# A change to a kernel

A Trainium2 kernel in raw Bass. Each change is traced through the code before it is run; then its result is given, and at the end why.

## The inputs

The reference program's inputs, by name, type and shape:

~~~text
x: float32 [50000, 128]
src: int32 [25000]
dst: int32 [25000]
edge_attr_128: float32 [25000, 128]
edge_type_8: int32 [25000]
edge_weight: float32 [25000]
L0_gnn_w1a: float32 [128, 64]
L0_gnn_b1a: float32 [64]
L0_gnn_w1b: float32 [64, 64]
L0_gnn_b1b: float32 [64]
L0_gnn_w2a: float32 [64, 256]
L0_gnn_b2a: float32 [256]
L0_gnn_w2b: float32 [256, 256]
L0_gnn_b2b: float32 [256]
L0_gnn_wl: float32 [256, 128]
L0_gnn_bl: float32 [128]
L1_gnn_bases: float32 [4, 128, 128]
L1_gnn_w_comp: float32 [8, 4]
L2_gnn_W: float32 [128, 128]
L2_gnn_bias: float32 [128]
L3_gnn_W: float32 [3, 128, 128]
L3_gnn_att_src: float32 [3, 128]
L3_gnn_att_dst: float32 [3, 128]
L3_gnn_W_e: float32 [3, 128, 128]
L3_gnn_att_edge: float32 [3, 128]
L3_gnn_bias: float32 [3, 128]
L3_gnn_ln_gamma: float32 [3, 128]
L3_gnn_ln_beta: float32 [3, 128]
~~~

## The kernel

This version passes the check below. Parts that the changes do not touch are left out, as marked.

~~~python
from contextlib import ExitStack
import numpy as np
import concourse.bass as bass
from concourse import mybir
F32 = mybir.dt.float32
I32 = mybir.dt.int32
BF16 = mybir.dt.bfloat16
ALU = mybir.AluOpType
ACT = mybir.ActivationFunctionType
AXX = mybir.AxisListType.X
N = 50000
E = 25000
D = 128
H = 64
CE = 127
G4 = 4
ROWP = 100
CHUNKS = 2 * ROWP
AG = CHUNKS // G4
SLOTS = 128 * CHUNKS
GN = 128 * G4
DG = -(-N // GN)
NPAD = DG * GN
XW = D + 4
RE = 2 * CE
EPS = 1e-5
FAR = 65535
BIG = 1e30
UN = 4
def steps(eng, count, lag, step, first=1):
    full = (count - 1) // UN
    for i in range(UN * first):
        step(i // UN, i % UN)
    with eng.Fori(first, full) as k:
        for u in range(UN):
            step(k, u)
    for i in range(full * UN, count + lag):
        step(i // UN, i % UN)
def live(k, u, lag, count):
    return not isinstance(k, int) or 0 <= UN * k + u - lag < count
def wait(eng, sem, value):
    if not isinstance(value, int) or value > 0:
        eng.wait_ge(sem, value)
class Chain:
    def __init__(self, eng, sem, per):
        self.eng, self.sem, self.per, self.j = eng, sem, per, per
# ... lines 47 to 53 left out
    def last(self, hold=None):
        if hold:
            hold(self.eng, (self.sem, self.n * self.per + self.j))
# ... lines 57 to 61 left out
class Net:
# ... lines 63 to 65 left out
    def scope(self, phase):
        ctx = ExitStack()
        nc = self.nc
        def sb(name, shape, dt=F32):
            return ctx.enter_context(nc.sbuf_tensor(f"{phase}_{name}", shape, dt))
# ... lines 71 to 73 left out
        def sem(name):
            sems.append(nc.alloc_semaphore(name=f"{phase}_{name}"))
            return sems[-1]
# ... lines 77 to 84 left out
        def sb(n, shape, dt=F32):
            return mem.enter_context(nc.sbuf_tensor(f"{name}_{n}", shape, dt))
# ... lines 87 to 89 left out
    def allocate(self, ctx):
        nc = self.nc
        self.begun = ctx.enter_context(nc.semaphore("begun"))
        def sb(name, shape, dt=F32):
            return ctx.enter_context(nc.sbuf_tensor(name, shape, dt))
        def dram(name, rows, width, dt=F32):
            return nc.dram_tensor(name, (rows, width), dt, kind="Internal").ap()
        self.ident = sb("ident", [128, 128])
        self.iota = sb("iota", [128, 128])
        self.msgs = sb("msgs", [128, CHUNKS, XW])
        self.slot_id = sb("slot_id", [128, CHUNKS], I32)
        self.q = sb("q", [128, CHUNKS])
        self.src_i = sb("src_i", [128, CHUNKS], I32)
        self.dst_i = sb("dst_i", [128, CHUNKS], I32)
        self.own_i = sb("own_i", [128, CHUNKS], I32)
# ... lines 105 to 110 stand in the diff
        self.dis = sb("dis", [128, CHUNKS])
        self.att_s = sb("att_s", [128, CHUNKS, 3])
        self.w_edge = sb("w_edge", [128, CHUNKS])
        self.w_self = sb("w_self", [128, CHUNKS])
# ... lines 115 to 137 left out
        self.t2 = dram("t_h1", SLOTS + NPAD, H)
        self.t3 = dram("t_x1", SLOTS + NPAD, D)
        self.t4 = dram("t_x2", SLOTS + 128, D)
        self.th = [dram(f"t_gat{l}", SLOTS + NPAD, XW) for l in range(3)]
        self.x3 = dram("t_x3", SLOTS + NPAD, D)
        self.xd = dram("t_xd", SLOTS, D)
        self.x2 = dram("t_x2s", SLOTS, D)
        self.flags = nc.dram_tensor("t_flags", (SLOTS,), BF16, kind="Internal").ap()
        self.where = dram("t_where", NPAD, 1, I32)
    def hold(self, eng, *waits):
        waits = [(sem, v if isinstance(v, int) else eng.to_reg(v)) for sem, v in waits]
        eng.wait_ge(self.begun, 1)
        for sem, value in waits:
            wait(eng, sem, value)
    def slots(self, t, k, u, lag=0):
        v = t[0:SLOTS, :].rearrange("(p c) f -> p c f", p=128)
        return v[:, bass.ds((UN * k + u - lag) * G4, G4), :]
    def nodes(self, t, k, u, lag=0, base=SLOTS):
        v = t[base:base + NPAD, :].rearrange("(g p j) f -> g p j f", p=128, j=G4)
        return v[bass.ds(UN * k + u - lag, 1), :, :, :].rearrange("g p j f -> p (g j) f")
    def weights_parts(self, sb, ps, sem):
# ... lines 159 to 166 left out
        loaded, ready, folded, turned, kept, made = (
            sem("w_loaded"), sem("ready"), sem("folded"), sem("w_turned"), sem("kept"), sem("made"))
        zeroed, stored, centred, columns = sem("zeroed"), sem("stored"), sem("centred"), sem("columns")
# ... lines 170 to 197 left out
        def store(sp):
            sp.wait_ge(zeroed, 1)
            sp.dma_start(self.t4[SLOTS:SLOTS + 128, :], spread[:, 3, :]).then_inc(stored, 16)
            sp.wait_ge(loaded, 16 * len(loads))
            sp.wait_ge(stored, 16)
        def fill(pool):
# ... lines 204 to 206 left out
            nc.gpsimd.memset(spread[:, 3, :], 0.0).then_inc(zeroed, 1)
            nc.gpsimd.memset(begin[:], 0.0).then_inc(self.begun, 1)
            pool.wait_ge(ready, 3)
            nc.gpsimd.affine_select(out=self.ident[:], in_=self.ident[:], compare_op=ALU.not_equal,
                                    fill=1.0, base=0, pattern=[[-1, 128]],
                                    channel_multiplier=1).then_inc(ready, 1)
# ... lines 213 to 269 left out
        def turn(pe):
# ... lines 271 to 276 left out
            nc.tensor.transpose(p_x[:, 3 * D:4 * D], wgr[:], self.ident[:]).then_inc(turned, 1)
# ... lines 278 to 294 left out
    def segments_parts(self, sb, ps, sem):
        nc, a = self.nc, self.a
        whole = E // RE
# ... lines 298 to 305 left out
        deg_tmp = sb("nodes", [128, NPAD // 128], I32)
# ... lines 307 to 309 left out
        loaded, cleared, told, v, turned, rows_done, gone = (
            sem("loaded"), sem("cleared"), sem("told"), sem("v"), sem("turned"), sem("rows_done"), sem("gone"))
# ... lines 312 to 324 left out
        def load(sp):
            sp.wait_ge(cleared, 4)
            for dst, src in dst_loads + other_loads:
                sp.dma_start(dst, src).then_inc(loaded, 16)
            sp.dma_start(wcomp[:], a["L1_gnn_w_comp"].rearrange("(o r) b -> o r b", o=1).to_broadcast([128, 8, 4])).then_inc(loaded, 16)
        def store(sp, zeroes):
# ... lines 331 to 342 stand in the diff
            nc.gpsimd.memset(raw[:].rearrange("p a b -> p (a b)"), 0).then_inc(cleared, 1)
            nc.gpsimd.memset(wr[:], 0.0).then_inc(cleared, 1)
            nc.gpsimd.memset(row[:].rearrange("p a b -> p (a b)"), 0.0).then_inc(cleared, 1)
        def tell(pool):
            nc.gpsimd.iota(halves(pos[:]), pattern=[[0, 2], [1, 128]], base=0, channel_multiplier=0,
                           allow_small_or_imprecise_dtypes=True).then_inc(told, 1)
            nc.gpsimd.iota(deg_tmp[:], pattern=[[1, NPAD // 128]], base=SLOTS,
                           channel_multiplier=NPAD // 128).then_inc(told, 1)
# ... lines 351 to 356 stand in the diff
        def find(dve):
            count = [0]
            def after(ins):
                count[0] += 1
# ... lines 361 to 367 stand in the diff
            at = lambda t: halves(t[:])[:, :, 1:128]
            nc.vector.tensor_tensor(at(start), cur, halves(dstf[:, 0:RE]), ALU.not_equal).then_inc(v, 1)
            nc.vector.tensor_tensor(at(self.end), cur, halves(dstf[:, 2:RE + 2]), ALU.not_equal).then_inc(v, 1)
            nc.vector.tensor_copy(halves(row[:, 0])[:, :, 1:128], halves(raw[:, 0])).then_inc(v, 1)
            nc.vector.tensor_scalar(halves(row[:, 1])[:, :, 1:128], cur, float(N - 1), None, ALU.min).then_inc(v, 1)
            nc.vector.tensor_copy(halves(row[:, 3])[:, :, 1:128], halves(wr[:])).then_inc(v, 1)
            nc.vector.tensor_copy(halves(row[:, 4])[:, :, 1:128], halves(raw[:, 1])).then_inc(v, 1)
            count[0] += 6
            dve.wait_ge(v, count[0])
            nc.vector.tensor_scalar(self.notend[:], self.end[:], -1.0, 1.0, ALU.mult, ALU.add).then_inc(v, 1)
            nc.vector.tensor_scalar(self.startneg[:], start[:], -BIG, None, ALU.mult).then_inc(v, 1)
            nc.vector.tensor_scalar(halves(row[:, 2])[:, :, 1:128], cur, float(-FAR), None, ALU.add).then_inc(v, 1)
            nc.vector.tensor_tensor(tmp[:], self.end[:], pos[:], ALU.mult).then_inc(v, 1)
            count[0] += 4
            dve.wait_ge(v, count[0])
# ... lines 383 to 403 left out
            dve.wait_ge(turned, 1)
            both = lambda t: t.rearrange("q (p j) -> q j p", j=2)
            of = lambda n: p[n][:, 0:CHUNKS].rearrange("q (j p) -> q j p", j=2)
            nc.vector.tensor_copy(both(self.src_i[:]), of(0)).then_inc(v, 1)
            nc.vector.tensor_copy(both(self.dst_i[:]), of(1)).then_inc(v, 1)
            nc.vector.tensor_copy(both(self.own_i[:]), of(2)).then_inc(v, 1)
            nc.vector.tensor_copy(both(wcol[:]), of(3)).then_inc(v, 1)
            nc.vector.tensor_copy(both(ty[:]), of(4)).then_inc(v, 1)
            nc.vector.tensor_copy(both(self.q[:]), of(5)).then_inc(v, 1)
            nc.vector.tensor_copy(self.flag_rows[:].rearrange("o a b -> o (a b)"), p[6][0:1, 0:2 * ROWP]).then_inc(v, 1)
# ... lines 414 to 420 stand in the diff
            for n in range(6):
                for j in range(2):
                    nc.tensor.transpose(p[n][:, j * ROWP:(j + 1) * ROWP], row[:, n, j * 128:(j + 1) * 128], idp)
            nc.tensor.transpose(p[6][0:1, 0:ROWP], self.preneg[:, 255:256], idp)
            nc.tensor.transpose(p[6][0:1, ROWP:2 * ROWP], self.open[:, 0:1], idp).then_inc(turned, 1)
# ... lines 426 to 428 left out
        ctx, sb, ps, sem = self.scope("st")
# ... lines 430 to 456 left out
    def gather_group(self, pool, k, u, count, idx, stage, staged, table, ring, width, arrived, freed, **bound):
        nc = self.nc
        def put(k, u):
            if not isinstance(k, int) or k > 0:
                pool.wait_ge(arrived[u], 16 * G4 * k)
            i = UN * k + u
            nc.gpsimd.tensor_copy(stage[:, u, :], idx[:, bass.ds(i * G4, G4)]).then_inc(staged, 1)
# ... lines 464 to 468 left out
        self.hold(pool, (staged, i + 1), *freed(k, u))
        for j in range(G4):
            nc.gpsimd.indirect_dma_start(
                out=ring[:, u, j, 0:width], out_offset=None, in_=table,
                in_offset=bass.IndirectOffsetOnAxis(ap=stage[:, u, j:j + 1], axis=0), **bound).then_inc(arrived[u], 16)
    def resident_gather(self, idx, table, width, arrived, chunks=range(CHUNKS), **bound):
        for c in chunks:
# ... lines 476 to 520 stand in the diff
        if part == 0:
            for j in range(G4):
                last = nc.vector.bn_stats(out=st[:, j, :], in_=rows(j))
            chain.put(last)
        elif part == 1:
            chain.last(self.hold)
# ... lines 527 to 538 left out
    def norm_apply(self, out, rows, rs, nb, tiles=range(G4)):
        for j in tiles:
            last = self.nc.scalar.activation(out[:, j, :], rows[:, j, :], ACT.Identity,
                                             bias=nb[:, j:j + 1], scale=rs[:, j:j + 1])
# ... lines 543 to 549 stand in the diff
            x = sb("x", [128, UN, G4, D])
            xt = sb("xt", [D, GN]); ha = sb("ha", [D, GN // 2]); ht = sb("ht", [D, GN // 2]); hh = sb("hh", [D, 2, 2, GN])
            h1 = sb("h1", [128, 2, G4, H])
            r = sb("r", [128, 2, G4, D]); x1 = sb("x1", [128, 2, G4, D]); v = sb("v", [128, 2, G4, D])
            x3 = sb("x3", [128, 2, G4, D]); x3t = sb("x3t", [D, GN]); h0 = sb("h0", [128, 2, G4, XW])
# ... lines 555 to 561 left out
            arrived = [sem(f"arrived{u}") for u in range(UN)]
            out2, out3, outx, outh = ([sem(f"{n}{u}") for u in range(2)] for n in ("out2_", "out3_", "outx_", "outh_"))
            names = ("pe_xt", "act_xt", "pe_a", "act_a", "pe_b", "act_b", "pe_h1", "dve_h1", "pe_c", "act_c",
                     "pe_o", "dve_r", "dve_inv", "act_rs", "dve_nb", "act_x1", "dve_v", "dve_inv2", "act_rs2",
                     "dve_nb2", "act_x3", "pe_x3t", "act_x3t", "pe_h0", "dve_h0", "link1", "link2", "cleared")
            s = {n: sem(n) for n in names}
            last_rows = (N - (DG - 1) * GN) // G4
            @block.sync
            def _(sp):
                sp.wait_ge(s["cleared"], 1)
                def step(k, u):
                    i = UN * k + u
                    if live(k, u, 0, DG):
                        wait(sp, s["dve_r"], i - UN + 1)
                        if isinstance(i, int) and i == DG - 1:
                            sp.dma_start(x[0:last_rows, u], a["x"][(DG - 1) * GN:N, :].rearrange("(p j) f -> p j f", j=G4)).then_inc(arrived[u], 16)
                        else:
                            t = a["x"][0:(DG - 1) * GN, :].rearrange("(g p j) f -> g p j f", p=128, j=G4)
                            sp.dma_start(x[:, u], t[bass.ds(i, 1)].rearrange("g p j f -> p (g j) f")).then_inc(arrived[u], 16)
                    for lag, done, table, rows, sems in ((2, "dve_h1", self.t2, h1, out2), (5, "act_x1", self.t3, x1, out3),
                                                         (7, "act_x3", self.x3, x3, outx), (9, "dve_h0", self.th[0], h0, outh)):
                        if live(k, u, lag, DG):
                            w = (u - lag) % 2
                            sp.wait_ge(s[done], i - lag + 1)
                            sp.dma_start(self.nodes(table, k, u, lag), rows[:, w]).then_inc(sems[w], 16)
                steps(sp, DG, 9, step, 3)
                for o in (out2, out3, outx, outh):
                    self.all_stored(sp, o, DG)
# ... lines 590 to 597 stand in the diff
                    i = UN * k + u
                    def folded(tiles):
                        if live(k, u, 2, DG):
                            if tiles[0] == 0:
                                pe.wait_ge(s["act_c"], i - 1)
                                wait(pe, s["dve_r"], i - 2)
# ... lines 604 to 617 left out
                    if live(k, u, 1, DG):
                        self.hold(pe, (s["act_a"], i), (s["dve_h1"], i - 1))
                        nc.tensor.matmul(p_b[:, 0:256], self.w1b2[:], ha[:], start=True, stop=True).then_inc(s["pe_b"], 1)
                    if live(k, u, 0, DG):
                        pe.wait_ge(arrived[u], 16 * (k + 1))
# ... lines 623 to 633 left out
                    if live(k, u, 0, DG):
                        pe.wait_ge(s["act_xt"], i + 1)
                        wait(pe, s["act_a"], i)
                        for b in range(2):
                            m = nc.tensor.matmul(p_a[b * H:(b + 1) * H, 0:256], self.w1a[:], xt[:, b * 256:(b + 1) * 256], start=True, stop=True)
                        m.then_inc(s["pe_a"], 1)
# ... lines 640 to 652 left out
            def _(act):
                def step(k, u):
# ... lines 655 to 663 left out
                    if live(k, u, 1, DG):
                        act.wait_ge(s["pe_b"], i)
                        wait(act, s["pe_c"], i - 1)
                        wait(act, s["pe_h1"], i - 1)
                        nc.scalar.activation(ht[:], p_b[:, 0:256], ACT.Relu, bias=self.b1b2[:]).then_inc(s["act_b"], 1)
                    if live(k, u, 0, DG):
                        act.wait_ge(s["pe_xt"], i + 1)
                        wait(act, s["pe_a"], i)
# ... lines 672 to 704 left out
            def _(dve):
                link1 = Chain(dve, s["link1"], 7)
                link2 = Chain(dve, s["link2"], 3)
                def step(k, u):
# ... lines 709 to 735 left out
                    if live(k, u, 3, DG):
# ... lines 737 to 739 left out
                        nc.vector.tensor_tensor(r[:, w3 % 2].rearrange("p a b -> p (a b)"), p_o[:],
                                                x[:, w3].rearrange("p a b -> p (a b)"), ALU.add).then_inc(s["dve_r"], 1)
                    rows_out(0)
                    if live(k, u, 3, DG):
                        dve.wait_ge(s["dve_r"], i - 2)
# ... lines 745 to 776 left out
    def select_group(self, m, k, u, lag, weight=None, tiles=range(G4)):
# ... lines 778 to 795 left out
    def ring_gather(self, nc, pool, sb, sem, idx, table, width, ring, arrived, freeing, per, count=AG, **bound):
# ... lines 797 to 803 left out
    def stored(self, eng, sems, k, u, lag):
        n = UN * k + u - lag
        if len(sems) == UN:
            if not isinstance(n, int):
                eng.wait_ge(sems[(u - lag) % UN], 16 * (k + (u - lag) // UN))
            elif n >= UN:
                eng.wait_ge(sems[n % UN], 16 * (n // UN))
        elif not isinstance(n, int):
            eng.wait_ge(sems[(u - lag) % 2], 16 * (2 * k + (u - lag) // 2))
        elif n >= 2:
            eng.wait_ge(sems[n % 2], 16 * (n // 2))
    def stored_rows(self, eng, sem, times):
        wait(eng, sem, 16 * G4 * times)
    def all_stored(self, eng, sems, count):
        for w, sem in enumerate(sems):
            eng.wait_ge(sem, 16 * ((count + len(sems) - 1 - w) // len(sems)))
    def hidden(self, g):
        t = self.msgs[0:H].rearrange("p (g c) f -> p g (c f)", c=G4)
# ... lines 822 to 835 stand in the diff
            rows = sb("rows", [128, UN + 1, G4, D]); tr = sb("tr", [D, 2, GN]); et_c = sb("et_c", [128, CHUNKS, 3])
            pick = sb("pick", [128, 8, CHUNKS])
            tmp = pick[:, 0:3]; e4, sums = (xd[0:ROWP, 2 * n:2 * n + 2].rearrange("p a b c -> p (a b c)").rearrange("p (n k) -> p n k", n=4) for n in range(2))
# ... lines 839 to 865 stand in the diff
                        wait(sp, s["pe_e"], i - UN + 1)
                        if isinstance(i, int) and i == 0:
                            sp.wait_ge(s["blank"], 2)
                            sp.dma_start(rows[1:128, 0, 0, :], attr[0:CE, :]).then_inc(s["first_e"], 16)
                            sp.dma_start(rows[:, 0, 1:G4, :], bass.AP(tensor=attr.tensor, offset=(CE - 1) * D,
                                                                      ap=[[D, 128], [CE * D, G4 - 1], [1, D]])).then_inc(arrivede[0], 16)
                        elif isinstance(i, int) and i == AG - 1:
                            sp.dma_start(rows[0:tail + 1, UN, 0, :], attr[i * G4 * CE - 1:E, :]).then_inc(s["last_e"], 16)
                        else:
                            v = bass.AP(tensor=attr.tensor, offset=(G4 * CE - 1) * D,
                                        ap=[[G4 * CE * D, AG - 2], [D, 128], [CE * D, G4], [1, D]])
                            sp.dma_start(rows[:, u], v[bass.ds(i - 1, 1)].rearrange("g p j f -> p (g j) f")).then_inc(arrivede[u], 16)
                    if live(k, u, 3, AG):
                        w = (u - 3) % 2
                        sp.wait_ge(s["dve_b"], i - 2)
                        sp.dma_start(self.slots(self.xd, k, u, 3), xb[:, w]).then_inc(outb[w], 16)
                    if live(k, u, 6, AG):
                        w = u % 2
                        sp.wait_ge(s["dve_h"], i - 5)
                        sp.dma_start(self.slots(self.t2, k, u, 6), h1[:, w]).then_inc(out2[w], 16)
                steps(sp, AG, 6, step, 2)
                self.all_stored(sp, out2, AG)
                self.all_stored(sp, outb, AG)
# ... lines 889 to 895 stand in the diff
                    times = 16 * (k + (0 if u < 1 else 1))
                    if live(k, u, 1, AG):
                        wait(pe, s["dve_s"], i - 2)
                        for j in range(G4):
                            t = nc.tensor.transpose(p_t[:, w, j * D:(j + 1) * D], msg((i - 1) * G4 + j), self.ident[:])
                        t.then_inc(s["pe_t"], 1)
                    if live(k, u, 3, AG):
                        pe.wait_ge(s["dve_r"], i - 2)
# ... lines 904 to 910 stand in the diff
                        t.then_inc(s["pe_x"], 1)
                        wait(pe, s["act_e"], i - 1)
                        if isinstance(i, int) and i == AG:
                            pe.wait_ge(s["last_e"], 16)
                            g = UN
                        else:
                            if isinstance(i, int) and i == 1:
                                pe.wait_ge(s["first_e"], 16)
                            pe.wait_ge(arrivede[v], times)
# ... lines 920 to 922 left out
                        t.then_inc(s["pe_e"], 1)
                    if live(k, u, 4, AG):
                        pe.wait_ge(s["act_a"], i - 3)
                        wait(pe, s["act_b"], i - 4)
                        nc.tensor.matmul(p_b[0:H, :], self.w1b[:], ha[:], start=True, stop=True).then_inc(s["pe_b"], 1)
                    if live(k, u, 2, AG):
                        pe.wait_ge(s["act_e"], i - 1)
                        wait(pe, s["dve_e"], i - 2)
                        for j in range(G4):
                            t = nc.tensor.matmul(p_r[:, 3 * j:3 * j + 3], tr[:, u % 2, j * D:(j + 1) * D], self.ve[:], start=True, stop=True)
                        t.then_inc(s["pe_r"], 1)
                    if live(k, u, 5, AG):
                        pe.wait_ge(s["act_b"], i - 4)
# ... lines 936 to 938 left out
                        t.then_inc(s["pe_h"], 1)
                for i in range(AG + 5):
                    step(i // UN, i % UN)
                pe.wait_ge(s["dve_e"], AG)
# ... lines 943 to 953 left out
                pe.wait_ge(s["runs"], 1)
                for n in range(4):
                    t = nc.tensor.matmul(p_b[0:ROWP, n:n + 1], run4[0:1, n, 0:ROWP], one[:], start=True, stop=True)
                t.then_inc(s["pe_in"], 1)
                pe.wait_ge(s["fixed"], 1)
# ... lines 959 to 962 left out
                t.then_inc(s["pe_cols"], 1)
            @block.scalar
            def _(act):
                def step(k, u):
                    i = UN * k + u
                    if live(k, u, 1, AG):
                        act.wait_ge(s["pe_e"], i)
                        wait(act, s["pe_r"], i - 2)
                        nc.scalar.activation(tr[:, (u - 1) % 2], p_e[:], ACT.Copy).then_inc(s["act_e"], 1)
                    if live(k, u, 3, AG):
                        act.wait_ge(s["pe_a"], i - 2)
                        wait(act, s["pe_b"], i - 3)
                        nc.scalar.activation(ha[:], p_a[0:H, :], ACT.Relu, bias=self.b1a[:]).then_inc(s["act_a"], 1)
                    if live(k, u, 4, AG):
                        act.wait_ge(s["pe_b"], i - 3)
                        nc.scalar.activation(self.hidden(i - 4), p_b[0:H, :], ACT.Relu, bias=self.b1b[:]).then_inc(s["act_b"], 1)
# ... lines 979 to 982 left out
            def _(dve):
                count = [0]
                def after(ins):
                    count[0] += 1
                    ins.then_inc(s["mix"], 1)
                    dve.wait_ge(s["mix"], count[0])
                nc.vector.memset(rows[:, 0, 0, :], 0.0).then_inc(s["blank"], 1)
                nc.vector.memset(rows[:, UN].rearrange("p b c -> p (b c)"), 0.0).then_inc(s["blank"], 1)
                for r in range(8):
                    nc.vector.tensor_scalar(pick[:, r], self.ty[:], float(r), None, ALU.is_equal).then_inc(s["mix"], 1)
                nc.vector.memset(one[:], 1.0).then_inc(s["mix"], 1)
                nc.vector.memset(run4[:], 0.0).then_inc(s["mix"], 1)
                count[0] += 10
                dve.wait_ge(s["mix"], count[0])
# ... lines 997 to 1002 left out
                def step(k, u):
                    i = UN * k + u
                    if live(k, u, 2, AG):
                        dve.wait_ge(s["pe_x"], i - 1)
                        dve.wait_ge(s["dve_s"], i - 1)
                        wait(dve, s["pe_a"], i - 3)
                        nc.vector.tensor_tensor(rt[:, u % 2], p_x[:], at[:, u % 2], ALU.add).then_inc(s["dve_r"], 1)
                    if live(k, u, 1, AG):
                        v, w = (u - 1) % UN, (u - 1) % 2
                        dve.wait_ge(s["pe_t"], i)
                        dve.wait_ge(arrivedf[v], 16 * (k + (0 if u < 1 else 1)))
                        wait(dve, s["dve_r"], i - 2)
                        if isinstance(i, int) and i == 1:
                            first = 0.0
                        else:
                            self.hold(dve, (s["dve_s"], i - 1))
# ... lines 1019 to 1025 stand in the diff
                        dve.wait_ge(s["pe_r"], i - 1)
                        nc.vector.tensor_copy(et_c[:, bass.ds((i - 2) * G4, G4), :],
                                              p_r[:, 0:3 * G4].rearrange("p (c l) -> p c l", l=3)).then_inc(s["dve_e"], 1)
                    if live(k, u, 5, AG):
                        w = (u - 5) % 2
                        dve.wait_ge(s["pe_h"], i - 4)
                        self.stored(dve, out2, k, u, 5)
# ... lines 1033 to 1039 left out
                dve.wait_ge(s["mix"], count[0])
# ... lines 1041 to 1050 left out
                last.then_inc(s["runs"], 1)
                dve.wait_ge(s["pe_in"], 1)
# ... lines 1053 to 1056 left out
                last.then_inc(s["fixed"], 1)
                dve.wait_ge(s["pe_cols"], 1)
                for n in range(4):
                    nc.vector.tensor_copy(self.deg[:, :, n].rearrange("q (p j) -> q j p", j=2),
                                          p_t[:, n // 2, (n % 2) * 256:(n % 2) * 256 + CHUNKS].rearrange("q (j p) -> q j p", j=2)).then_inc(s["mix"], 1)
                count[0] += 4
                dve.wait_ge(s["mix"], count[0])
# ... lines 1064 to 1068 left out
                dve.wait_ge(s["fin"], 3)
                for l in range(3):
                    nc.vector.tensor_tensor(self.deg[:, :, 1 + l], self.deg[:, :, 1 + l], tmp[:, 1, :], ALU.mult).then_inc(s["fin"], 1)
# ... lines 1072 to 1077 stand in the diff
        ctx, sb, ps, sem = self.scope("dg")
# ... lines 1079 to 1087 stand in the diff
        with ctx:
            ring = sb("ring", [128, UN, G4, H]); xd = sb("xd", [128, UN, G4, D]); fl = sb("fl", [128, UN, GN], BF16)
            at = sb("at", [H, 2, GN]); rt = sb("rt", [H, 2, GN])
            hh = sb("hh", [D, 2, 2, GN]); y = sb("y", [128, UN, G4, D]); x1 = sb("x1", [128, 2, G4, D])
# ... lines 1092 to 1098 left out
            out3 = [sem(f"out3_{u}") for u in range(2)]
# ... lines 1100 to 1104 left out
            def _(pool):
                self.ring_gather(nc, pool, sb, sem, self.row_i, self.t2, H, ring, garr, s["pe_t"], 1)
            @block.sync
            def _(sp):
                def step(k, u):
                    i = UN * k + u
                    if live(k, u, 0, AG):
                        wait(sp, s["dve_s"], i - UN + 1)
                        f = self.flags[bass.ds(i * GN, GN)].rearrange("(o n) -> o n", o=1).to_broadcast([128, GN])
                        sp.dma_start(fl[:, u], f).then_inc(arrivedf[u], 16)
                    if live(k, u, 3, AG):
                        w = (u - 3) % UN
                        wait(sp, s["dve_y"], i - 3 - UN + 1)
                        sp.dma_start(xd[:, w], self.slots(self.xd, k, u, 3)).then_inc(arrivedx[w], 16)
                    if live(k, u, 8, AG):
                        w = u % 2
                        sp.wait_ge(s["act_x1"], i - 7)
                        sp.dma_start(self.slots(self.t3, k, u, 8), x1[:, w]).then_inc(out3[w], 16)
# ... lines 1123 to 1125 left out
            def _(pe):
                def step(k, u):
# ... lines 1128 to 1138 left out
                    def first(t):
                        if live(k, u, 3, AG):
                            if t == 0:
                                pe.wait_ge(s["dve_r"], i - 2)
# ... lines 1143 to 1145 left out
                    if live(k, u, 1, AG):
# ... lines 1147 to 1150 left out
                        t.then_inc(s["pe_t"], 1)
# ... lines 1152 to 1216 left out
                        nc.vector.tensor_tensor_scan(at[:, w], fl[0:H, f], p_t[0:H, w], start, ALU.mult, ALU.add).then_inc(s["dve_s"], 1)
# ... lines 1218 to 1220 left out
                        nc.vector.tensor_tensor(rt[:, u % 2], self.hidden(i - 2), at[:, u % 2], ALU.add).then_inc(s["dve_r"], 1)
# ... lines 1222 to 1230 left out
    def phase_rgcn(self):
        nc = self.nc
        ctx, sb, ps, sem = self.scope("rg")
        with ctx:
            ring = sb("ring", [128, UN, G4, D]); x1 = sb("x1", [128, UN, G4, D])
# ... lines 1236 to 1241 left out
            arrived = [sem(f"arrived{u}") for u in range(UN)]
            outx = [sem(f"outx_{u}") for u in range(UN)]; outz = [sem(f"outz_{u}") for u in range(2)]
# ... lines 1244 to 1248 left out
            def _(pool):
                stage = sb("g_stage", [128, UN, G4], I32)
                staged = sem("g_staged")
                def step(k, u):
# ... lines 1253 to 1256 left out
                    if live(k, u, 8, AG):
# ... lines 1258 to 1260 left out
                        else:
                            times = n // 2 if isinstance(n, int) else 2 * k + (u - 8) // 2
# ... lines 1263 to 1437 left out
    def gat_rows_out(self, rows, p_h, inv=None, half=(0, 1)):
# ... lines 1439 to 1445 left out
    def gat_att(self, rows, p_h, group, half=(0, 1)):
# ... lines 1447 to 1450 left out
    def phase_gcn(self):
        nc = self.nc
        ctx, sb, ps, sem = self.scope("gc")
        with ctx:
            ring = sb("ring", [128, UN, G4, D]); x2 = sb("x2", [128, UN, G4, D]); fl = sb("fl", [128, UN, GN], BF16)
# ... lines 1456 to 1460 left out
            arrived = [sem(f"arrived{u}") for u in range(UN)]
            arrivedf = [sem(f"arrivedf{u}") for u in range(UN)]
            outx = [sem(f"outx_{u}") for u in range(UN)]; outh = [sem(f"outh_{u}") for u in range(2)]
# ... lines 1464 to 1469 left out
                self.ring_gather(nc, pool, sb, sem, self.row4_i, self.t4, D, ring, garr, s["pe_t"], 1)
# ... lines 1471 to 1563 left out
                        nc.vector.tensor_tensor(x2[:, w], x2[:, w], self.each(self.bg[:]), ALU.add).then_inc(s["dve_b"], 1)
# ... lines 1565 to 1584 left out
                        nc.vector.tensor_tensor_scan(at[:, w], fl[:, f], p_t[:, w], start, ALU.mult, ALU.add).then_inc(s["dve_s"], 1)
# ... lines 1586 to 1596 left out
    def phase_gat_nodes(self, layer):
        nc = self.nc
        last_layer = layer == 2
        ctx, sb, ps, sem = self.scope(f"n{layer}")
        with ctx:
# ... lines 1602 to 1604 left out
            arrived = [sem(f"arrived{u}") for u in range(UN)]
            outs = [sem(f"outs{u}") for u in range(UN)]
            got = sem("got")
# ... lines 1608 to 1745 left out
    def phase_gat_weights(self, layer):
        nc = self.nc
        ctx, sb, ps, sem = self.scope(f"s{layer}")
        with ctx:
# ... lines 1750 to 1801 left out
            def _(dve):
                count = [0]
                def after(ins):
                    count[0] += 1
                    ins.then_inc(v, 1)
                    dve.wait_ge(v, count[0])
# ... lines 1808 to 1886 left out
    def phase_gat_sums(self, layer):
        nc = self.nc
        last_layer = layer == 2
        ctx, sb, ps, sem = self.scope(f"a{layer}")
        with ctx:
# ... lines 1892 to 1895 left out
            arrived = [sem(f"arrived{u}") for u in range(UN)]
# ... lines 1897 to 1934 left out
            if last_layer:
                @block.gpsimd
                def _(pool):
                    def step(k, u):
                        i = UN * k + u
                        if live(k, u, 8, AG):
# ... lines 1941 to 1944 left out
                            for j in range(G4):
                                nc.gpsimd.indirect_dma_start(
                                    out=self.out, out_offset=bass.IndirectOffsetOnAxis(ap=stage[:, u, j:j + 1], axis=0),
                                    in_=res[:, u, j, :], in_offset=None, bounds_check=N - 1,
                                    oob_is_err=False).then_inc(outs[u], 16)
# ... lines 1950 to 2032 left out
                        nc.vector.tensor_tensor_scan(tt[:, v], fl[:, v], p_t[:, v % 2], first, ALU.mult, ALU.add).then_inc(s["dve_s"], 1)
# ... lines 2034 to 2104 left out
~~~

## The check

Each version is built for the chip and then run in the instruction-level simulator with its race detector on. The run must end, and the outputs must be finite and agree with the reference within bounds. A version can fail by a data race, a semaphore race, a deadlock, NaN or inf, wrong values, a read of memory that it has not written, or a refusal by the build. The simulator fills memory that was never written with NaN and refuses most reads of bytes that still belong to an earlier tile. The race detector takes semaphore waits and drains, with what follows from them, as order. Queue order serves between TensorE's matmuls and transposes, except in the row-tile case below; on another engine it does not order a compute instruction's write after an earlier compute instruction's read, whatever the distance. It also counts as data races, when nothing orders them, two engines on one PSUM bank and 32-partition quadrant, reads included; two matmuls from different row tiles of one tiling mode into one bank and quadrant; and two Pool instructions in which different Q7 cores both read or both write the same 16 partitions, the cores being counted from each operand's start partition. A wait on an engine's compute instruction covers its earlier compute instructions. Most reads of SBUF or PSUM bytes last written under another tensor's name are refused, padding included.

## Change 1, to the kernel above

~~~diff
--- before.py
+++ after.py
@@ -105,6 +105,7 @@
         self.row_i = sb("row_i", [128, CHUNKS], I32)
         self.row4_i = sb("row4_i", [128, CHUNKS], I32)
         self.zero_id = sb("zero_id", [128, CHUNKS], I32)
+        self.put_i = sb("put_i", [128, CHUNKS], I32)
         self.ty = sb("ty", [128, CHUNKS]); self.wcol = sb("wcol", [128, CHUNKS]); self.wcomp = sb("wcomp", [128, 8, 4])
         self.coef = sb("coef", [128, 4, CHUNKS])
         self.deg = sb("deg", [128, CHUNKS, 4])
@@ -331,12 +332,9 @@
             sp.wait_ge(told, 2)
             sp.dma_start(self.where.rearrange("(p t) o -> p (t o)", p=128), deg_tmp[:]).then_inc(gone, 16)
             sp.wait_ge(zeroes, 16)
-            for n in range(2):
-                sp.dma_start(self.msgs[0:1, n * ROWP:(n + 1) * ROWP, 0:D],
-                             self.t4[SLOTS:SLOTS + ROWP, :].rearrange("(o c) f -> o c f", o=1)).then_inc(gone, 16)
             sp.wait_ge(flagged, 1)
             sp.dma_start(self.flags.rearrange("(p k) -> p k", p=ROWP), goes16[:]).then_inc(gone, 16)
-            sp.wait_ge(gone, 64)
+            sp.wait_ge(gone, 32)
             sp.wait_ge(loaded, 16 * n_loads)
         def clear(pool):
             nc.gpsimd.memset(dst_raw[:], FAR).then_inc(cleared, 1)
@@ -351,6 +349,7 @@
             nc.gpsimd.iota(self.slot_id[:], pattern=[[1, CHUNKS]], base=0,
                            channel_multiplier=CHUNKS).then_inc(told, 1)
             nc.gpsimd.iota(self.zero_id[:], pattern=[[0, CHUNKS]], base=SLOTS, channel_multiplier=1).then_inc(told, 1)
+            nc.gpsimd.iota(self.put_i[:], pattern=[[0, CHUNKS]], base=N, channel_multiplier=1).then_inc(told, 1)
             nc.gpsimd.memset(self.end[:], 0.0).then_inc(told, 1)
             nc.gpsimd.memset(start[:], 0.0).then_inc(told, 1)
             nc.gpsimd.memset(self.startneg[:], 0.0).then_inc(told, 1)
@@ -361,7 +360,7 @@
                 ins.then_inc(v, 1)
                 dve.wait_ge(v, count[0])
             dve.wait_ge(loaded, 16 * n_loads)
-            dve.wait_ge(told, 7)
+            dve.wait_ge(told, 8)
             after(nc.vector.tensor_copy(dstf[:], dst_raw[:]))
             after(nc.vector.memset(dstf[0:1, 0:1], -1.0))
             cur = halves(dstf[:, 1:RE + 1])
@@ -414,7 +413,10 @@
             count[0] += 7
             dve.wait_ge(v, count[0])
             after(nc.vector.tensor_scalar(self.flag_goes[:], self.flag_rows[:, 0, :], -1.0, None, ALU.is_gt))
-            after(nc.vector.memset(self.src_i[0:1, :], FAR))
+            nc.vector.memset(self.src_i[0:1, :], 0).then_inc(v, 1)
+            nc.vector.tensor_tensor(self.put_i[:], self.own_i[:], self.put_i[:], ALU.min).then_inc(v, 1)
+            count[0] += 2
+            dve.wait_ge(v, count[0])
         def turn(pe):
             pe.wait_ge(rows_done, 1)
             idp = self.ident[0:ROWP, 0:ROWP]
@@ -476,45 +478,41 @@
             self.nc.gpsimd.indirect_dma_start(
                 out=self.msgs[:, c, 0:width], out_offset=None, in_=table,
                 in_offset=bass.IndirectOffsetOnAxis(ap=idx[:, c:c + 1], axis=0), **bound).then_inc(arrived, 16)
-    def slot_gathers(self, pool, ring, sem):
+    def slot_gathers(self, pool, ring, sem, arrived, turned, copied):
         nc, a = self.nc, self.a
         got, mapped = sem("g_got"), sem("g_mapped")
-        arrived, stored = ([sem(f"g_{n}{u}") for u in range(UN)] for n in ("arrived", "stored"))
-        lag = 2
-        self.msgs_got = got
-        self.rows_stored = [(stored[u], 16 * ((AG - u + UN - 1) // UN)) for u in range(UN)]
-        self.resident_gather(self.src_i, a["x"], D, got, bounds_check=N - 1, oob_is_err=False)
-        for i in range(AG + lag):
-            if i < AG:
-                u = i % UN
-                if i >= UN:
-                    self.hold(pool, (stored[u], 16 * (i // UN)))
-                for j in range(G4):
-                    nc.gpsimd.indirect_dma_start(
-                        out=ring[:, u, j, :], out_offset=None, in_=a["x"],
-                        in_offset=bass.IndirectOffsetOnAxis(ap=self.dst_i[:, i * G4 + j:i * G4 + j + 1], axis=0)).then_inc(arrived[u], 16)
-            if i >= lag:
-                n = i - lag
-                pool.wait_ge(arrived[n % UN], 16 * G4 * (n // UN + 1))
-                pool.dma_start(self.slots(self.xd, n // UN, n % UN), ring[:, n % UN]).then_inc(stored[n % UN], 16)
+        self.map_taken, self.zeroed = sem("g_taken"), sem("g_zeroed")
+        def rows(i):
+            u = i % UN
+            if i >= UN:
+                pool.wait_ge(turned, i - UN + 1)
+                pool.wait_ge(copied, i - UN + 1)
+            for j in range(G4):
+                nc.gpsimd.indirect_dma_start(
+                    out=ring[:, u, j, :], out_offset=None, in_=a["x"],
+                    in_offset=bass.IndirectOffsetOnAxis(ap=self.dst_i[:, i * G4 + j:i * G4 + j + 1], axis=0)).then_inc(arrived[u], 16)
+        def look(c):
+            nc.gpsimd.indirect_dma_start(
+                out=self.row_i[:, c:c + 1], out_offset=None, in_=self.where,
+                in_offset=bass.IndirectOffsetOnAxis(ap=self.src_i[:, c:c + 1], axis=0)).then_inc(self.map_taken, 16)
+        self.resident_gather(self.src_i, a["x"], D, got)
         for c in range(CHUNKS):
             nc.gpsimd.indirect_dma_start(
-                out=self.where, out_offset=bass.IndirectOffsetOnAxis(ap=self.own_i[:, c:c + 1], axis=0),
-                in_=self.slot_id[:, c:c + 1], in_offset=None, bounds_check=N - 1, oob_is_err=False).then_inc(mapped, 16)
-        for row_store, times in self.rows_stored:
-            pool.wait_ge(row_store, times)
+                out=self.where, out_offset=bass.IndirectOffsetOnAxis(ap=self.put_i[:, c:c + 1], axis=0),
+                in_=self.slot_id[:, c:c + 1], in_offset=None).then_inc(mapped, 16)
+        for i in range(UN):
+            rows(i)
         pool.wait_ge(got, 16 * CHUNKS)
+        for n in range(2):
+            pool.dma_start(self.msgs[0:1, n * ROWP:(n + 1) * ROWP, 0:D],
+                           self.t4[SLOTS:SLOTS + ROWP, :].rearrange("(o c) f -> o c f", o=1)).then_inc(self.zeroed, 16)
         pool.wait_ge(mapped, 16 * CHUNKS)
-    def map_gathers(self, pool, sem):
-        nc = self.nc
-        self.map_taken, blank = sem("g_taken"), sem("g_blank")
-        nc.gpsimd.memset(self.row_i[:], SLOTS + N).then_inc(blank, 1)
-        pool.wait_ge(blank, 1)
-        for c in range(CHUNKS):
-            nc.gpsimd.indirect_dma_start(
-                out=self.row_i[:, c:c + 1], out_offset=None, in_=self.where,
-                in_offset=bass.IndirectOffsetOnAxis(ap=self.src_i[:, c:c + 1], axis=0),
-                bounds_check=N - 1, oob_is_err=False).then_inc(self.map_taken, 16)
+        ahead = CHUNKS - (AG - UN)
+        for c in range(ahead):
+            look(c)
+        for i in range(UN, AG):
+            rows(i)
+            look(ahead + i - UN)
         pool.wait_ge(self.map_taken, 16 * CHUNKS)
     def norm_part(self, part, rows, st, mv, inv, chain):
         nc = self.nc
@@ -543,7 +541,7 @@
         return last
     def each(self, row):
         return row.rearrange("p (o f) -> p o f", o=1).to_broadcast([128, G4, row.shape[1]])
-    def dense_part(self, block, sem, ring, pool_sem):
+    def dense_part(self, block, sem, pool_program):
         nc, a = self.nc, self.a
         mem, sb, ps = self.part("de")
         with mem:
@@ -590,8 +588,7 @@
             @block.gpsimd
             def _(pool):
                 nc.gpsimd.memset(x[:].rearrange("p a b c -> p (a b c)"), 0.0).then_inc(s["cleared"], 1)
-                self.slot_gathers(pool, ring, pool_sem)
-                self.map_gathers(pool, pool_sem)
+                pool_program(pool)
             @block.tensor
             def _(pe):
                 def step(k, u):
@@ -822,14 +819,14 @@
         if isinstance(g, int):
             return t[:, g, 0:GN]
         return t[:, bass.ds(g, 1), 0:GN].rearrange("p o f -> p (o f)")
-    def gin1_part(self, block, sem):
+    def gin1_part(self, block, sem, xd, arrived, turned, copied):
         nc, a = self.nc, self.a
         mem, sb, ps = self.part("g1")
         attr = a["edge_attr_128"]
         tail = E - (AG - 1) * G4 * CE
         assert 0 < tail < CE
         with mem:
-            xd = sb("xd", [128, UN, G4, D]); fl = sb("fl", [128, UN, GN], BF16)
+            fl = sb("fl", [128, UN, GN], BF16)
             at = sb("at", [D, 2, GN]); rt = sb("rt", [D, 2, GN]); ha = sb("ha", [H, GN]);
             xb = sb("xb", [128, 2, G4, D])
             h1 = sb("h1", [128, 2, G4, H])
@@ -839,27 +836,22 @@
             edge4 = sb("edge4", [1, 4, ROWP]); run4 = sb("run4", [1, 4, ROWP + 1]); in4 = sb("in4", [ROWP, 4]); one = sb("one", [1, 1])
             p_t = ps("p_t", (128, 2, 512)); p_x, p_e, p_r, p_a, p_b, p_h = (
                 ps(n) for n in ("p_x", "p_e", "p_r", "p_a", "p_b", "p_h"))
-            arrived = [sem(f"arrived{u}") for u in range(UN)]
             arrivedf = [sem(f"arrivedf{u}") for u in range(UN)]
             arrivede = [sem(f"arrivede{u}") for u in range(UN)]
             out2 = [sem(f"out2_{u}") for u in range(2)]; outb = [sem(f"outb_{u}") for u in range(2)]
-            names = ("pe_t", "pe_x", "pe_e", "pe_r", "pe_a", "pe_b", "pe_h", "act_e", "act_a", "act_b", "dve_s", "dve_r", "dve_e",
+            names = ("pe_t", "pe_e", "pe_r", "pe_a", "pe_b", "pe_h", "act_e", "act_a", "act_b", "dve_s", "dve_r", "dve_e",
                      "dve_h", "fin", "root", "least", "blank", "first_e", "last_e", "mix", "pe_rows", "rows4", "pe_ends",
-                     "runs", "pe_in", "fixed", "pe_cols", "dve_b", "blank_rows")
+                     "runs", "pe_in", "fixed", "pe_cols", "blank_rows")
             s = {n: sem(n) for n in names}
+            s["pe_x"], s["dve_b"] = turned, copied
             idp = self.ident[0:ROWP, 0:ROWP]
             msg = lambda c: self.msgs[:, bass.ds(c, 1), 0:D].rearrange("p o f -> p (o f)")
             @block.sync
             def _(sp):
                 sp.dma_start(self.t2[SLOTS + N:SLOTS + N + 128, :], self.t4[SLOTS:SLOTS + 128, 0:H]).then_inc(s["blank_rows"], 16)
-                for row_store, times in self.rows_stored:
-                    sp.wait_ge(row_store, times)
                 def step(k, u):
                     i = UN * k + u
                     if live(k, u, 0, AG):
-                        wait(sp, s["pe_x"], i - UN + 1)
-                        wait(sp, s["dve_b"], i - UN + 1)
-                        sp.dma_start(xd[:, u], self.slots(self.xd, k, u)).then_inc(arrived[u], 16)
                         wait(sp, s["dve_s"], i - UN + 1)
                         f = self.flags[bass.ds(i * GN, GN)].rearrange("(o n) -> o n", o=1).to_broadcast([128, GN])
                         sp.dma_start(fl[:, u], f).then_inc(arrivedf[u], 16)
@@ -889,7 +881,7 @@
                 sp.wait_ge(s["blank_rows"], 16)
             @block.tensor
             def _(pe):
-                pe.wait_ge(self.msgs_got, 16 * CHUNKS)
+                pe.wait_ge(self.zeroed, 32)
                 def step(k, u):
                     i = UN * k + u
                     v, w = (u - 1) % UN, (u - 1) % 2
@@ -904,7 +896,7 @@
                         wait(pe, s["act_a"], i - 3)
                         nc.tensor.matmul(p_a[0:H, :], self.w1a[:], rt[:, (u - 3) % 2], start=True, stop=True).then_inc(s["pe_a"], 1)
                     if live(k, u, 1, AG):
-                        pe.wait_ge(arrived[v], times)
+                        pe.wait_ge(arrived[v], G4 * times)
                         wait(pe, s["dve_r"], i - 1)
                         for j in range(G4):
                             t = nc.tensor.transpose(p_x[:, j * D:(j + 1) * D], xd[:, v, j, :], self.ident[:])
@@ -1019,7 +1011,7 @@
                             first = at[:, u % 2, GN - 1:GN]
                         nc.vector.tensor_tensor_scan(at[:, w], fl[:, v], p_t[:, w], first, ALU.mult, ALU.add).then_inc(s["dve_s"], 1)
                     if live(k, u, 2, AG):
-                        dve.wait_ge(arrived[(u - 2) % UN], 16 * (k + (0 if u < 2 else 1)))
+                        dve.wait_ge(arrived[(u - 2) % UN], 16 * G4 * (k + (0 if u < 2 else 1)))
                         self.stored(dve, outb, k, u, 2)
                         nc.vector.tensor_tensor(xb[:, u % 2], xd[:, (u - 2) % UN], self.each(self.bc[:]), ALU.add).then_inc(s["dve_b"], 1)
                     if live(k, u, 2, AG):
@@ -1072,6 +1064,8 @@
                 dve.wait_ge(s["root"], 1)
                 nc.vector.tensor_tensor(self.dis[:], self.dis[:], tmp[:, 2, :], ALU.mult).then_inc(s["fin"], 1)
                 dve.wait_ge(self.map_taken, 16 * CHUNKS)
+                nc.vector.memset(self.row_i[0:1, :], SLOTS + N).then_inc(s["least"], 1)
+                dve.wait_ge(s["least"], 1)
                 nc.vector.tensor_tensor(self.row4_i[:], self.row_i[:], self.zero_id[:], ALU.min).then_inc(s["least"], 1)
     def phase_dense_gin1(self):
         nc = self.nc
@@ -1079,9 +1073,11 @@
         with ctx:
             ring = sb("g_ring", [128, UN, G4, D])
             block = ctx.enter_context(nc.Block())
-            self.dense_part(block, lambda n: sem("de_" + n), ring, sem)
+            arrived = [sem(f"g_arrived{u}") for u in range(UN)]
+            turned, copied = sem("g1_turned"), sem("g1_copied")
+            self.dense_part(block, lambda n: sem("de_" + n), lambda pool: self.slot_gathers(pool, ring, sem, arrived, turned, copied))
             nc.multi_engine_barrier([e.engine for e in (nc.sync, nc.tensor, nc.scalar, nc.vector)])
-            self.gin1_part(block, lambda n: sem("g1_" + n))
+            self.gin1_part(block, lambda n: sem("g1_" + n), ring, arrived, turned, copied)
     def phase_gin2(self):
         nc = self.nc
         ctx, sb, ps, sem = self.scope("g2")
~~~

### Trace

1. The hunks in order.
 - allocate: new SBUF `put_i` [128, 200] int32.
 - segments store: two DMAs zeroing `msgs[0:1]` removed; `gone` target 64 becomes 32.
 - tell: new iota into `put_i`, base N, multiplier 1; `told` gains one.
 - find: `told` 7 becomes 8.
 - find tail: `src_i[0:1]` set to 0 instead of FAR; `put_i = min(own_i, put_i)`; `count` += 2.
 - slot_gathers: the ring goes straight to gin1; the x gather and the `where` scatter lose their bounds; msgs row 0 is zeroed by Pool DMAs; map lookups are interleaved.
 - dense_part and gin1_part: signatures, Pool program, `xd` = ring, `arrived` counted by 16*G4, `pe_x`/`dve_b` are passed in, `zeroed` replaces `msgs_got`.
 - gin1 end: memset `row_i[0:1]` to SLOTS+N, then the min into `row4_i`.
 - phase_dense_gin1: creates the semaphores.

2. Stores in segments. Former increments of `gone`: where 16, two msgs 32, flags 16, total 64. Now 16+16 = 32. The count agrees. `sp.wait_ge(zeroes, 16)` stays.

3. `told`. Printed increments: pos, deg_tmp, slot_id, zero_id, put_i, end, start, startneg = 8. Before it was 7 with seven lines. Agreement. SP waits `told` 2 for deg_tmp: it is the second instruction, and a wait on an engine's compute instruction covers its earlier compute instructions; unchanged order.

4. `put_i` contents. Iota gives N + p for all columns, p 0..127, so 50000..50127. `own_i` comes from row 2, `cur - FAR` in part, with lines 383 to 403 left out: presumably end-masked, giving the node for an end slot and FAR elsewhere. min(own, N+p): a node id below N stays; FAR 65535 becomes N+p, at most 50127. `where` has NPAD rows: GN = 512, DG = ceil(50000/512) = 98, NPAD = 50176. 50127 < 50176, in bounds. Column 0 (slot partition 0) is the lead-in of each row; row 2's first column was not written by the `1:128` line, so its value is 0 from memset unless the left-out lines add FAR. Under the old bound the same own_i value would write row 0, so nothing new there: `min(0, N)` = 0 as before. Values 0..65535 are exact in fp32, so the DVE min on int32 is exact.

5. Does the order of `put_i` hold? The min reads `own_i`, written in the group of seven closed by `dve.wait_ge(v, count[0])`, and `put_i` from Pool, covered by `told` 8. The in-place min reads and writes the same element. The memset of `src_i` follows its copy, behind the same wait. After the two instructions `count[0] += 2` and a wait to that count. Before, `after` closed each one; the helper adds 1. The flag_goes `after` sits before and increments itself. All agree. Does anything else count `v` against a total? Lines 298 to 324 may; no printed line does.

6. Pool reads `put_i`, `src_i`, `dst_i` in the next phase. The scope change with lines 426 to 456 is left out; `src_i` was already read by Pool there, so the same phase boundary covers `put_i`, written just before the same final wait.

7. Duplicates in the scatter. Each column's DMA scatters 128 rows, partition p to index `put_i[p, c]`. Non-end slots go to N+p, unique within a DMA by p. Across DMAs, column c and c+1 both write N+p, with no wait between them: 200 scatters to the same `where` rows 50000..50127. Is that a data race? Formerly the FAR rows were dropped by the bounds check. Two DMAs writing one DRAM byte unordered is the kind of race the check names. The Trainium skill states that nothing orders DMAs across engines, and that only a completion semaphore does. Yet the detector must know indirect targets: if it takes data-dependent addresses exactly, the overlap is a write-write race; if it took the whole `where` tensor, the old kernel's 200 scatters would already overlap, and it passes. Also own value 0 of partition 0, if present, was written by every column before. So the old code bears on this: if `own_i[0, c]` were 0 for all c, node 0 would have been overwritten by slot ids of partition 0; the map would be wrong, so the left-out code must put FAR there. The printed code thus does not show an exact overlap accepted before in this table.

8. A comparable access: final layer scatters to `self.out` with `bounds_check=N - 1`, and the dropped rows there never overlap either. So whether the detector handles indirect writes by value remains unsettled. Nobody reads rows 50000 and up: the lookups use `src_i`, source node ids below N (partition 0: 0). The values are therefore harmless. `where` was filled by deg_tmp in the earlier phase.

9. x gather: `src_i` now in 0..N-1 everywhere? Row 0 was unclipped raw src; padding of raw is memset 0, printed (`raw ... 0`). Slots past E hold 0, and row column 0 is memset 0 then FAR, now 0. So no index leaves x. `row` memsets 0. Msgs partition 0 receives x[0] and is then zeroed.

10. msgs zeroing. `pool.wait_ge(got, 16 * CHUNKS)` precedes the two DMAs from t4[SLOTS:SLOTS+100], each 100 columns, into partition 0: 200 columns. `zeroed` reaches 32; PE waits 32. t4's zero rows come from the weights phase under `zeroes`/`stored`. The transposes read msgs 0:D of all partitions; PE's wait on `zeroed` follows Pool's wait on `got`, so the gather is covered transitively. Does `hidden` write msgs before? ScalarE writes `msgs[0:H]` group i-4 after PE's chain, so later than the read and the zero. Columns c beyond D in msgs: GN of G4*XW = 528, written by ScalarE.

11. Ring reuse. `rows(i)` for i ≥ 4 waits `turned >= i-3` and `copied >= i-3`. For i=4: turned 1 (transposes of group 0) and copied 1. AG = 50; i=49 waits 46. PE group n increments `pe_x` once, DVE increments `dve_b` once. Good. Previously the gathers' ring waits on Pool before touching; the held ones now rest on these semaphores. `arrived[u]` reaches 64 per trip; PE waits `G4 * times`, times = 16*(k + ...): i=1 (k=0,u=1): 64. i=4: u=0, v=3, times 16*1 = 64: group 3, good. i=5: v=0, 128. DVE i=2: 64. i=5: u=1, v=3, k=1: 64, group 3. Good. Could group 4's increments overtake group 0's wait on `arrived[0]`? They follow `turned` and `copied`, both after their waits. No semaphore race.

12. Deadlock. Pool runs rows 0..3, waits got, zeroes, waits mapped, looks 154 (200 - 46), then rows 4 with one look each: 154 + 45 = 199. Pool's rows 4 need gin1 on PE and DVE, which starts after dense; Pool is not in the barrier among SP, PE, ACT, DVE. Dense waits on Pool only for `cleared`, done first. The final DVE wait on `map_taken` 3200 comes after the main loop. PE order: gin1 group 0 transposes need `arrived` group 0 and `zeroed`. No cycle. `pe.wait_ge(self.zeroed, 32)` uses an attribute set in slot_gathers, traced when dense_part decorates, earlier.

13. row_i: each look writes one column of all partitions; the first write is now complete (no bound drop), so no memset is needed. DVE memset of partition 0 to SLOTS+N follows `map_taken`; `least` gains 1, waited at 1, with the next increment the min. Is `least` incremented elsewhere before? Lines 1064 to 1068 and some of 997 to 1056 are not shown; the root/least semaphores were pre-existing and the min's increment is 1. If earlier code incremented `least`, the wait 1 would pass early; not shown. Same value as formerly for FAR rows: SLOTS+N, so the meaning holds. Lookups read `where` after `mapped` 3200.

14. The `xd` name: `self.xd` slots still written by SP from xb, read in gin2; formerly also holding Pool's rows, now not read. Tile `ring` lives in the outer scope, so gin1 frees its own 8 KiB copy. `put_i` costs 800 bytes, with the ring shared: space falls.

15. Weighing. Values, counts and ordering close everywhere except the repeated spare rows N+p of `where` across unordered scatters. The design gives each partition its own spare row, which suits uniqueness within one DMA only. Whether the detector resolves indirect targets per row is not shown; the old scatters with whole-tensor targets passed. The likelier forecast is a pass, with the riskiest access being those scatters, their contents closed by lookups that use only `src_i` below N; a data race is the alternative.

Verdict before the run: it passes the check (chance of passing: 66 in 100).

### Result

The version failed with a data race.

~~~text
RaceCondition: Single-core race (core 0)
WRITE(t_where) without proper synchronization with prior op WRITE(t_where) that updates dg_g_mapped to 16, but this WRITE only waited on dg_g_mapped >= 0. Both are SDMA packets (numbered per (queue, engine) ring, over the whole run, in the order their producers registered them): prior is packet #200 on SWDGE queue 0 (qPoolDynamic) engine 0; current is packet #201 on SWDGE queue 0 (qPoolDynamic) engine 0: same ring (engine 0), but no packet from #200 up to (not including) #201 carries DMB or WB, and a bit on the later packet itself orders nothing before it. Remedy: DMB or WB on the earlier pack [cut]
Prior Instruction I-1236 :  PL DMACopy out=[dt.int32@t_where_set:[[1, 50176], [1, 1]]] in=[dt.int32@slot_id_set:[[200, 128], [1, 1]], dt.int32@put_i_set:[[200, 128], [1, 1]], R[Pool_last_index_1234]] queue=qPoolDynamic mode=Copy oob_is_err=True cce_op=AluOpType.bypass single_packet=False ant_dge_precooked=False  update:S[dg_g_mapped]+=16
Current Instruction I-1239 :  PL DMACopy out=[dt.int32@t_where_set:[[1, 50176], [1, 1]]] in=[dt.int32@slot_id_set+1:[[200, 128], [1, 1]], dt.int32@put_i_set+1:[[200, 128], [1, 1]], R[Pool_last_index_1237]] queue=qPoolDynamic mode=Copy oob_is_err=True cce_op=AluOpType.bypass single_packet=False ant_dge_precooked=False  update:S[dg_g_mapped]+=16
~~~

## Trying a fix

Step 7: packets #200 and #201 are columns 0 and 1 of `put_i`, whose non-end slots share spare row N+p, unordered. The scatter's bound must drop these again. Step 13's doubt stands too: `least` could count earlier work in lines not shown, so the new memset gets its own semaphore.

~~~diff
--- before.py
+++ after.py
@@ -500,5 +500,5 @@
             nc.gpsimd.indirect_dma_start(
                 out=self.where, out_offset=bass.IndirectOffsetOnAxis(ap=self.put_i[:, c:c + 1], axis=0),
-                in_=self.slot_id[:, c:c + 1], in_offset=None).then_inc(mapped, 16)
+                in_=self.slot_id[:, c:c + 1], in_offset=None, bounds_check=N - 1, oob_is_err=False).then_inc(mapped, 16)
         for i in range(UN):
             rows(i)
@@ -842,5 +842,5 @@
             names = ("pe_t", "pe_e", "pe_r", "pe_a", "pe_b", "pe_h", "act_e", "act_a", "act_b", "dve_s", "dve_r", "dve_e",
                      "dve_h", "fin", "root", "least", "blank", "first_e", "last_e", "mix", "pe_rows", "rows4", "pe_ends",
-                     "runs", "pe_in", "fixed", "pe_cols", "blank_rows")
+                     "runs", "pe_in", "fixed", "pe_cols", "blank_rows", "lead")
             s = {n: sem(n) for n in names}
             s["pe_x"], s["dve_b"] = turned, copied
@@ -1065,6 +1065,6 @@
                 nc.vector.tensor_tensor(self.dis[:], self.dis[:], tmp[:, 2, :], ALU.mult).then_inc(s["fin"], 1)
                 dve.wait_ge(self.map_taken, 16 * CHUNKS)
-                nc.vector.memset(self.row_i[0:1, :], SLOTS + N).then_inc(s["least"], 1)
-                dve.wait_ge(s["least"], 1)
+                nc.vector.memset(self.row_i[0:1, :], SLOTS + N).then_inc(s["lead"], 1)
+                dve.wait_ge(s["lead"], 1)
                 nc.vector.tensor_tensor(self.row4_i[:], self.row_i[:], self.zero_id[:], ALU.min).then_inc(s["least"], 1)
     def phase_dense_gin1(self):
~~~

Spare indices start at N, so the bound N - 1 drops every one, and each real node is written once, as in the passing kernel. `mapped` still reaches 16 per scatter. The semaphore `lead` has one increment and one wait, and the change had freed more semaphores than this adds. A second fault could still hide in the shared ring or the row zeroing, but their counts close in the trace, so a pass is likely. Chance of passing: 83 in 100.

The patched version failed with a data race.

~~~text
RaceCondition: Single-core race (core 0)
WRITE(g1_pick) without proper synchronization with prior op READ(de_h0) that updates dg_de_outh_0 to 784, but this WRITE only waited on dg_de_outh_0 >= 768 since its last clear or decrement (1 increments before that are not counted). The prior op is SDMA packets on HWDGE queue of SP (qSPDynamicHW) engines 0,1,2,3,4,5,6,7,8,9,10,11,12,13,14,15 (#501 on engine 0).
Prior Instruction I-620 :  SP DMACopy wait:S[dg_de_dve_h0]>=97 out=[dt.float32@t_gat0_set+9867264:[[528, 128], [1, 528]]] in=[dt.float32@de_h0_set:[[1056, 128], [1, 528]]] queue=qSPDynamicHW mode=Copy oob_is_err=True cce_op=AluOpType.bypass single_packet=False ant_dge_precooked=True  update:S[dg_de_outh_0]+=16
[cut]
~~~

### A second try, on top of the first

The `t_where` race is gone; one that it hid shows. Without `xd`, `gin1_part`'s tiles start 8192 bytes lower. Counting printed shapes from a common start, `de_h0` takes bytes 40960 to 45184 and `pick` now 37216 to 43616, formerly 45408 to 51808. Group 96's store reads `h0` and raises `outh` 0 to 49 * 16 = 784; DVE's `pick` writes have waited for 768 only, likely the reuse wait in dense. SP waits for 784 before the barrier, yet the message gives DVE no such order; the current instruction is cut. Removing `xd` set it off. DVE must itself wait for both `outh` semaphores before its first gin1 write. That also covers `edge4`, over the same tile, and earlier store reads on the same rings. Restoring 8192 spare bytes would merely hide the overlap.

~~~diff
--- before.py
+++ after.py
@@ -560,4 +560,5 @@
             arrived = [sem(f"arrived{u}") for u in range(UN)]
             out2, out3, outx, outh = ([sem(f"{n}{u}") for u in range(2)] for n in ("out2_", "out3_", "outx_", "outh_"))
+            self.h0_out = outh
             names = ("pe_xt", "act_xt", "pe_a", "act_a", "pe_b", "act_b", "pe_h1", "dve_h1", "pe_c", "act_c",
                      "pe_o", "dve_r", "dve_inv", "act_rs", "dve_nb", "act_x1", "dve_v", "dve_inv2", "act_rs2",
@@ -979,4 +980,5 @@
                     ins.then_inc(s["mix"], 1)
                     dve.wait_ge(s["mix"], count[0])
+                self.all_stored(dve, self.h0_out, DG)
                 nc.vector.memset(rows[:, 0, 0, :], 0.0).then_inc(s["blank"], 1)
                 nc.vector.memset(rows[:, UN].rearrange("p b c -> p (b c)"), 0.0).then_inc(s["blank"], 1)
~~~

DVE now waits for 784 on both `outh` semaphores, so the last `h0` reads have ended before `pick` or any later DVE tile is written. SP issues those stores without needing gin1, so the wait cannot deadlock, and no tile or count changes. The remaining risk is another overlap from the moved tiles; the printed writes of SP and ACT fall on tiles whose uses precede the last `dve_h0`, so a pass is likelier than not. Chance of passing: 76 in 100.

The patched version passed the check.

The pass bears out both data-race repairs; the patched version was not run on a chip. The bound and the DVE wait cure the races, but the spare rows are given up: `put_i`, its iota and its min are idle and could go. `lead` rests on a guess at left-out lines and is unproven alone. "before its first gin1 write": before `pick` suffices. Spare bytes would not "merely hide the overlap" of `pick` and `h0`: at 45408 there is none; the changed kernel was not run in that layout.

## Why change 1 failed

By the check, two unordered writes to the same DRAM bytes are a data race. Before the change, `bounds_check=N - 1, oob_is_err=False` dropped the FAR slots. After it, `put_i` sends them to row N + p in every column, and no wait stands between the scatters of two columns.

The Trainium skill's DMA page leaves such scatters unordered on a chip too. However, the printed lookups take `src_i` node ids, so no printed line reads the spare rows; there likely only the checker objects (not run).

The second race has its own rule: reused bytes need the old tile's last DMA read ordered before the new write. The old offset of `pick` lay past `h0`. Why the barrier did not carry SP's wait to DVE, no printed line shows, so whether a chip would meet this race is open.

The trace in hindsight. Step 7 found the first fault: "200 scatters to the same `where` rows 50000..50127". Step 8 left it unsettled, and step 15 set it aside with "the old scatters with whole-tensor targets passed".

That inference runs backwards. The old scatters had the same whole-tensor target and no waits between them, and they passed. Whole-tensor comparison was thus excluded, which left comparison by the rows actually written. A pass would have needed a detector that skips indirect writes or takes the order of one queue between them, and nothing shown supports either. That nobody reads those rows bears on values, not on a write-write race.

The second fault was missed. Step 14 saw that "gin1 frees its own 8 KiB copy" but counted it only as space. It did not recount which dense tiles the later gin1 tiles now cover. Step 12 used the barrier only to rule out a deadlock. No step listed the stores still reading dense tiles when gin1 begins to write. Step 15's "Values, counts and ordering close everywhere except the repeated spare rows" is therefore false.

To carry over. When a scatter's bounds check is replaced by spare rows, check that those rows are distinct across all scatters in flight together, not only within one DMA; rows that nobody reads still count as a write-write race for this checker. When a tile leaves a reused region, recount the offsets of the tiles after it and which pending DMA reads they now cover.
